# A change to a kernel

A Trainium2 kernel in raw Bass. Each change is traced through the code before it is run; then its result is given, and at the end why.

## The inputs

From the reference program:

~~~python
kernel_name = 'mk_cond_resid_d2_seqx_r8_9a8d7d'
~~~

The reference program's inputs, by name, type and shape:

~~~text
x: float32 [128, 32, 256]
itok_Bx257_0_4111: int32 [128, 257]
itok_B_37_3939: int32 [128]
itok_B_0_7: int32 [128]
fside_8xS_0: float32 [8, 32]
L0_cond_Wq: float32 [256, 256]
L0_cond_Wk: float32 [128, 256]
L0_cond_Wv: float32 [128, 256]
L0_cond_Wo: float32 [256, 256]
L0_cond_q_norm_scale: float32 [32]
L0_cond_k_norm_scale: float32 [32]
L0_cond_k_blocks: float32 [4112, 4, 16, 32]
L0_cond_v_blocks: float32 [4112, 4, 16, 32]
L1_cond_weights: float32 [8, 32, 32]
~~~

## The kernel

This version passes the check below. Parts that the changes do not touch are left out, as marked.

~~~python
from contextlib import ExitStack
import concourse.bass as bass
from concourse import mybir
ALU = mybir.AluOpType
ACT = mybir.ActivationFunctionType
AX = mybir.AxisListType.X
F32 = mybir.dt.float32
BF16 = mybir.dt.bfloat16
I32 = mybir.dt.int32
I16 = mybir.dt.int16
P = 128
B, T, D = 128, 32, 256
G, M, HD = 4, 2, 32
HALF = HD // 2
GH = G * HD
BLOCK = 16
NBLK = 257
CBLK = 16 * NBLK
WINDOW = 128
TILES = B * T // P
SEEN_AT = 7
K_SCATTERS, Q_SCATTERS = 14, 5
BT = P // T
ROW = 2 * GH
PAIR = 2
NR = 80
WIN = PAIR * NR
NSUB = 8
NW = 3
JW = WINDOW // BLOCK + 3
RB = BLOCK // PAIR
RING = 8
LAG = 1
GT = 4
NGRP = TILES // GT
SCALE = float(D) ** -0.5
EPS = 1e-6
BIG = 2.0 ** 100
MISS = 131072.0
MAGIC = 12582912.0
INV2PI = 0.15915494309189535
TWO_PI = (6.28125, 0.00193500518798828125, 3.019915981956753e-07)
HALF_PI = 1.5707963267948966
PI_IN = 3.1415925
CONST_COLS = [("iota", NBLK), ("upos", WIN), ("inv", HALF), ("jwin", JW), ("tcol", 1), ("batch", 1), ("oprow", RB), ("eps", 1),
              ("ident", P), ("dmask", T), ("blk1", P), ("bdm", BT), ("earlier", 5 * P)]
CO = {}
NCONST = 0
# ... lines 49 to 51 left out
def attention_kernel(nc, xT, x, table, p0, p0T, subj, wkvT, wqT, woT, qs, ks, cache, wsub, consts, sel4, out):
    blk_dram = nc.dram_tensor("block_scratch", [B, JW], F32, kind="Internal").ap()
    ws_dram = nc.dram_tensor("subject_scratch", [B, HD * (HD + 1)], F32, kind="Internal").ap()
    merged = nc.dram_tensor("merged_blocks", [B * NW * BLOCK, ROW], F32, kind="Internal").ap()
    mask_dram = nc.dram_tensor("mask_scratch", [TILES, T, BT, WIN], BF16, kind="Internal").ap()
    with ExitStack() as ctx:
        def sb(name, shape, dt=F32):
            return ctx.enter_context(nc.sbuf_tensor(name, shape, dt))
        def sem(name):
            return ctx.enter_context(nc.semaphore(name))
        bank = [ctx.enter_context(nc.psum_tensor(f"bank{i}", [P, 512], F32)) for i in range(8)]
# ... lines 63 to 73 left out
        slot = sb("slot", [P, JW])
# ... lines 75 to 94 left out
        sel9 = sb("sel9", [P, RB + 1])
        gidx = sb("gidx", [NR, 2, B], I32)
        gcur = [sb(f"gcur{i}", [NR, 2, BT], I32) for i in range(2)]
        dabs = sb("dabs", [P, NW, BLOCK])
        sel16 = sb("sel16", [P, BLOCK])
        dst_bt = sb("dst_bt", [P, T])
        sidx = sb("sidx", [P, TILES], I32)
        subj_i = sb("subj_i", [P, 1], I32)
        small_i = sb("small_i", [BT, 2, TILES], I32)
        small = sb("small", [BT, 2, TILES])
        pos = sb("pos", [P, TILES])
        par = sb("par", [P, TILES])
# ... lines 107 to 109 left out
        nlo2 = sb("nlo2", [P, TILES])
        mrow = sb("mrow", [P, TILES, PAIR, NR], BF16)
        trig = sb("trig", [P, 5, TILES, HALF])
        ang, kk, red, sn, cs = (trig[:, i, :, :] for i in range(5))
        minus_sn = ang
        ccss = {w: (sb(f"cc_{w}", [P, TILES, HD]), sb(f"ss_{w}", [P, TILES, HD])) for w in "kq"}
        mask = [sb(f"mask{i}", [P, BT, WIN], BF16) for i in range(2)]
        wsg = sb("wsg", [P, TILES, HD + 1])
        sq = sb("sq", [P, 2, GT * 2 * GH])
        ra = sb("ra", [P, 2, GT * 2 * GH])
        ssum = sb("ssum", [P, 2, GT * 8])
        rms = sb("rms", [P, 2, GT * 8])
        rin = sb("rin", [P, 2, GT * 8])
        nrm_rb = sb("nrm_rb", [P, 2, 2, GT * 2 * GH])
        nrm, rb = nrm_rb[:, 0, :, :], nrm_rb[:, 1, :, :]
        wall = ra[:, :, :].rearrange("p k n -> p (k n)")[:, 0:HD * (HD + 1)]
        qT = sb("qT", [P, TILES, M, P])
        kv_all = sb("kv_all", [P, RING, PAIR, 2, GH])
        kv = [kv_all[:, i, :, :, :] for i in range(RING)]
        blk_st = [nrm_rb[:, :, :, :].rearrange("p a k n -> p (a k n)"),
                  kv_all[:, :, :, :, :].rearrange("p r a b c -> p (r a b c)")]
        qbd = [sb(f"qbd{i}", [P, BT, M, P]) for i in range(2)]
        tflat = trig[:, :, :, :].rearrange("p a t d -> p (a t d)")
        kT, sm, pr = ([tflat[:, (2 * a + i) * 2 * WIN:(2 * a + i + 1) * 2 * WIN].rearrange("p (m w) -> p m w", m=2)
                       for i in range(2)] for a in range(3))
        nmax = [sb(f"nmax{i}", [P, M]) for i in range(2)]
        pT = [sb(f"pT{i}", [P, PAIR, M, P]) for i in range(2)]
        rsum = [sb(f"rsum{i}", [P, BT * M]) for i in range(2)]
        rinv = sb("rinv", [P, BT * M])
        rdiag = rb[:, 0, 0:256].rearrange("p (a t) -> p a t", t=T)
        oT = rb[:, 0, 256:512].rearrange("p (m b t) -> p m b t", m=M, b=BT)
        rbc = rb[:, 0, 512:768].rearrange("p (a t) -> p a t", t=T)
        xin = [a[:, 0:D] for a in (tab, junk)]
        x1 = [nrm[:, i, 0:D] for i in range(2)]
        ob = [nrm[:, i, D:2 * D] for i in range(2)]
        wbd = [sb(f"wbd{i}", [P, BT, HD]) for i in range(2)]
        def c(name):
            return cst[:, CO[name][0]:CO[name][1]]
        ident = c("ident")
        cst_in = sem("cst_in")
        idx_in = sem("idx_in")
# ... lines 151 to 185 left out
        proj_done = sem("proj_done")
        sq_done = sem("sq_done")
        ss_done = sem("ss_done")
        rms_done = sem("rms_done")
        rin_done = sem("rin_done")
        nrm_done = sem("nrm_done")
        vcopy = sem("vcopy")
        ra_done = sem("ra_done")
        rb_done = sem("rb_done")
        rope_done = sem("rope_done")
        qt_ps = sem("qt_ps")
        qt_done = sem("qt_done")
        scat = sem("scat")
        old_in = [sem(f"old_in{i}") for i in range(RING)]
        win_in = [sem(f"win_in{i}") for i in range(RING)]
        gcur_done = sem("gcur_done")
        pool_passed = sem("pool_passed")
        dve_passed = sem("dve_passed")
        kt_ps = sem("kt_ps")
        kt_done = sem("kt_done")
        s_done = sem("s_done")
        sm_done = sem("sm_done")
        exp_done = sem("exp_done")
        pt_ps = sem("pt_ps")
        pt_done = sem("pt_done")
        pv_done = sem("pv_done")
        rinv_done = sem("rinv_done")
        rdiag_done = sem("rdiag_done")
        r_done = sem("r_done")
        rbc_done = sem("rbc_done")
        on_done = sem("on_done")
# ... lines 217 to 225 left out
        NB1 = 2 * NGRP
        proj_bank = [(bank[a], bank[a + 1]) for a in (0, 2, 6)]
        def alone(eng, sem_):
            eng.sem_inc(sem_, 1)
        def sizes(cnt):
            heads = G if cnt < NGRP else 2 * G
            return cnt % 2, "k" if cnt < NGRP else "q", heads, GT * heads * HD, cnt % NGRP
        def rope_a(eng, cnt):
            k, w, heads, n, grp = sizes(cnt)
            eng.wait_ge(nrm_done, cnt + 1)
            if cnt >= 2:
                eng.wait_ge(rope_done, cnt - 1)
            a = nrm[:, k, 0:n].rearrange("p (t h d) -> p t h d", t=GT, h=heads)
            cc = ccss[w][0][:, grp * GT:(grp + 1) * GT, :].rearrange("p t (o d) -> p t o d", o=1)\
                .broadcast_to([P, GT, heads, HD])
            eng.tensor_tensor(ra[:, k, 0:n].rearrange("p (t h d) -> p t h d", t=GT, h=heads), a, cc, ALU.mult)\
                .then_inc(ra_done, 1)
        def runs(emit):
            def driver(eng):
                emit(0, True, False)
                with eng.Fori(1, B // 8 - 1) as it:
                    emit(it, False, False)
                emit(B // 8 - 1, False, True)
            return driver
        @block.sync
        def _(sp):
# ... lines 252 to 255 left out
            def load_xt(grp):
                sp.dma_start(qT[:, grp * GT:(grp + 1) * GT, :, :], xT[:, grp * GT:(grp + 1) * GT, :, :]).then_inc(xt_in[grp], 16)
# ... lines 258 to 269 left out
            for q in range(BT):
                sp.dma_start(wsg[q * HD:(q + 1) * HD, :, :],
                             ws_dram.rearrange("(i q) (c e) -> q c i e", q=BT, c=HD)[q]).then_inc(ws_in, 16)
            sp.wait_ge(blk_out[0], 16)
            for grp in range(6, NGRP):
                load_xt(grp)
            sp.wait_ge(mask_out, 16 * BT)
            def load_mask(tile, k):
                for g in range(G):
                    sp.dma_start(mask[k][g * T:(g + 1) * T, :, :].rearrange("t q w -> t (q w)"),
                                 mask_dram[bass.ds(tile, 1), :, :, :].rearrange("i t q w -> (i t) (q w)"))\
                        .then_inc(mask_in[k], 16)
            def load_x(tile, k):
                sp.dma_start(xin[k][:, :], x[bass.ts(tile, P), :]).then_inc(x_in[k], 16)
            def store(tile, k):
                sp.wait_ge(ob_done, tile + 1)
                sp.dma_start(out[bass.ts(tile, P), :], ob[k][:, :]).then_inc(o_out[k], 16)
            def step(it, first, last_):
                for k in range(2):
                    tile = it * 2 + k
                    if not first:
                        store(tile - 2, k)
                    if not last_:
                        sp.wait_ge(sm_done, tile * 4 + 4)
                        load_mask(tile + 2, k)
                    if not (first and k == 0 or last_ and k == 1):
                        sp.wait_ge(x1_done, tile)
                        load_x(tile + 1, 1 - k)
# ... lines 298 to 306 left out
        def _(pool):
# ... lines 308 to 315 left out
            def fetch_blocks(i, w):
                pool.indirect_dma_start(blk_st[i], None, cache.rearrange("(r a) c -> r (a c)", a=BLOCK),
                                        bass.IndirectOffsetOnAxis(ap=blk_i[:, w:w + 1], axis=0),
                                        bounds_check=CBLK - 1, oob_is_err=False).then_inc(blk_in[i], 16)
            def store_blocks(i, w):
                pool.wait_ge(blk_in[i], 16)
                pool.dma_start(merged.rearrange("(b w o) c -> b w (o c)", w=NW, o=BLOCK)[:, w, :], blk_st[i])\
                    .then_inc(blk_out[w], 16)
# ... lines 324 to 328 left out
            def tables(w, sc_):
                cc, ss = ccss[w]
                lo_b, hi_b = (sc_[:, h * HALF:(h + 1) * HALF].rearrange("p (o d) -> p o d", o=1)
                              .broadcast_to([P, TILES, HALF]) for h in range(2))
                pool.tensor_tensor(cc[:, :, 0:HALF], cs[:, :, :], lo_b, ALU.mult)
                pool.tensor_tensor(cc[:, :, HALF:HD], cs[:, :, :], hi_b, ALU.mult)
                pool.tensor_tensor(ss[:, :, 0:HALF], minus_sn[:, :, :], hi_b, ALU.mult)
                pool.tensor_tensor(ss[:, :, HALF:HD], sn[:, :, :], lo_b, ALU.mult).then_inc(rope_rdy, 1)
# ... lines 337 to 342 left out
            def scatter(i):
                if i % GT == 0:
                    pool.wait_ge(rope_done, i // GT + 1)
                    pool.wait_ge(vcopy, 2 * (i // GT) + 2)
                pool.indirect_dma_start(merged, bass.IndirectOffsetOnAxis(ap=sidx[:, i:i + 1], axis=0), kvn[:, i, :], None,
                                        bounds_check=B * NW * BLOCK - 1, oob_is_err=False).then_inc(scat, 16)
            for w in range(NW):
# ... lines 350 to 352 left out
            goals = [K_SCATTERS + Q_SCATTERS * grp // 2 for grp in range(NGRP)]
            for grp, start in enumerate([0] + goals[:-1]):
                for i in range(start, min(goals[grp], TILES)):
                    scatter(i)
# ... lines 357 to 359 left out
            def gather_old(index, k):
                pool.indirect_dma_start(kv[k][0:NR, :, :, :].rearrange("p a b c -> p (a b c)"), None,
                                        cache.rearrange("(r a) c -> r (a c)", a=PAIR),
                                        bass.IndirectOffsetOnAxis(ap=index, axis=0),
                                        bounds_check=CBLK * RB - 1, oob_is_err=False).then_inc(old_in[k], 16)
            def gather_new(index, k):
                pool.indirect_dma_start(kv[k][0:NR, :, :, :].rearrange("p a b c -> p (a b c)"), None,
                                        merged.rearrange("(r a) c -> r (a c)", a=PAIR),
                                        bass.IndirectOffsetOnAxis(ap=index, axis=0),
                                        bounds_check=B * NW * RB - 1, oob_is_err=False).then_inc(win_in[k], 16)
            pool.wait_ge(gidx_rdy, 1)
            pool.wait_ge(zeroed, 8)
            for n in range(4):
                gather_old(gidx[:, 0, n:n + 1], n)
            pool.wait_ge(scat, 16 * TILES)
            for n in range(RING - LAG):
                pool.wait_ge(old_in[n], 16)
                gather_new(gidx[:, 1, n:n + 1], n)
                if n + 4 < RING:
                    gather_old(gidx[:, 0, n + 4:n + 5], n + 4)
            def step(it, first, last_):
                for k in range(2):
                    tile = it * 2 + k
                    if not last_:
                        pool.wait_ge(gcur_done, tile + 1)
                    for j in range(4):
                        if not last_:
                            pool.wait_ge(pv_done, tile * 4 + (j + 1))
                            alone(pool, pool_passed)
                            gather_old(gcur[k][:, 0, j:j + 1], 4 * k + j)
                        if last_ and (k == 1 or j >= LAG):
                            continue
                        kn, jn = (k, j - LAG) if j >= LAG else (1 - k, j + 4 - LAG)
                        pool.wait_ge(old_in[4 * kn + jn], 16 * (it + (1 if kn > k else 2)))
                        alone(pool, pool_passed)
                        gather_new(gidx[:, 1, 4 + jn:5 + jn] if first and kn > k else gcur[kn][:, 1, jn:jn + 1], 4 * kn + jn)
            runs(step)(pool)
        @block.scalar
        def _(act):
            act.dma_start(small_i[:, 0, :], p0T).then_inc(small_in, 16)
            act.dma_start(sel4_sb[:, :], sel4).then_inc(small_in, 16)
            act.dma_start(wkv[:, :, :], wkvT.rearrange("(c p) n -> p c n", p=P)).then_inc(w_in, 16)
            act.dma_start(wq[:, :, :], wqT.rearrange("(c p) n -> p c n", p=P)).then_inc(w_in, 16)
            act.dma_start(wo[:, :, :], woT.rearrange("(m p) n -> p m n", p=P)).then_inc(w_in, 16)
            act.dma_start(qs_sb[:, :], qs.partition_broadcast(P)).then_inc(w_in, 16)
            act.dma_start(ks_sb[:, :], ks.partition_broadcast(P)).then_inc(w_in, 16)
            u2 = c("upos").rearrange("p (e n) -> p e n", e=PAIR)
            NLOW = WINDOW // PAIR
            def masks(tiles):
                for i in tiles:
                    nc.scalar.activation(mrow[:, i, :, 0:NLOW], u2[:, :, 0:NLOW], ACT.Relu, bias=lo[:, i:i + 1], scale=-BIG)
                    nc.scalar.activation(mrow[:, i, :, NLOW:NR], u2[:, :, NLOW:NR], ACT.Relu, bias=hi[:, i:i + 1], scale=BIG)\
                        .then_inc(mrow_rdy, 1)
            def store_masks():
                act.wait_ge(mrow_rdy, TILES)
                for q in range(BT):
                    act.dma_start(mask_dram[:, :, q, :].rearrange("i t w -> t i w"),
                                  mrow[q * T:(q + 1) * T, :, :, :].rearrange("p i e n -> p i (e n)")).then_inc(mask_out, 16)
            act.wait_ge(cst_in, 16)
            act.wait_ge(bounds_rdy, 1)
            masks(range(0, 8))
            act.wait_ge(ang_rdy, 1)
            nc.scalar.activation(sn[:, :, :], red[:, :, :], ACT.Sin).then_inc(sin_done, 1)
            act.wait_ge(ang_rdy, 2)
            nc.scalar.activation(cs[:, :, :], kk[:, :, :], ACT.Sin).then_inc(sin_done, 1)
            nc.scalar.activation(minus_sn[:, :, :], red[:, :, :], ACT.Sin, scale=-1.0).then_inc(sin_done, 1)
            def root(grp_cnt, k, n):
                act.wait_ge(ss_done, grp_cnt + 1)
                nc.scalar.activation(rms[:, k, 0:n], ssum[:, k, 0:n], ACT.Sqrt, bias=c("eps"), scale=1.0 / HD)\
                    .then_inc(rms_done, 1)
            def squares(cnt):
                k = cnt % 2
                for h in range(2):
                    act.wait_ge(proj_done, cnt * 2 + (h + 1))
                    if h == 0 and cnt >= 2:
                        act.wait_ge(ss_done, cnt - 1)
                    ps = proj_bank[cnt % 3][h]
                    src = ps[:, :].rearrange("p (t n) -> p t n", t=2)
                    if cnt == SEEN_AT // GT and h == 0:
                        act.wait_ge(found_ps, 1)
                    if cnt < NGRP:
                        nc.scalar.activation(sq[:, k, h * 2 * GH:(h + 1) * 2 * GH].rearrange("p (t n) -> p t n", t=2),
                                             src[:, :, 0:GH], ACT.Square).then_inc(sq_done, 1)
                        nc.scalar.activation(kvn[:, slice(cnt * GT + 2 * h, cnt * GT + 2 * h + 2), GH:ROW], src[:, :, GH:2 * GH], ACT.Copy)\
                            .then_inc(vcopy, 1)
                    else:
                        nc.scalar.activation(sq[:, k, h * 4 * GH:(h + 1) * 4 * GH], ps[:, :], ACT.Square)\
                            .then_inc(sq_done, 1)
            def evac(grp):
                for h in range(2):
                    act.wait_ge(qt_ps, 2 * grp + h + 1)
                    nc.scalar.activation(qT[:, slice(grp * GT + 2 * h, grp * GT + 2 * h + 2), :, :].rearrange("p t m q -> p (t m q)"),
                                         bank[4 + h][:, :], ACT.Copy).then_inc(qt_done, 1)
            def clear_kv(i):
                act.wait_ge(blk_out[1], 16)
                act.wait_ge(blk_out[2], 16)
                zero = c("iota")[64:P, 0:1].broadcast_to([P - 64, RING // 4 * PAIR * ROW])
                nc.scalar.activation(kv_all[64:P, i * RING // 4:(i + 1) * RING // 4, :, :, :].rearrange("p r a b c -> p (r a b c)"),
                                     zero, ACT.Copy).then_inc(zeroed, 1)
            squares(0)
            squares(1)
            masks(range(8, 14))
            for cnt in range(2 * NGRP):
                if cnt >= 2:
                    squares(cnt)
                if cnt < 6:
                    masks(range(14 + 3 * cnt, 17 + 3 * cnt))
                elif cnt == 6:
                    store_masks()
                if 8 <= cnt < 12:
                    clear_kv(cnt - 8)
                root(cnt, cnt % 2, GT * G if cnt < NGRP else GT * 2 * G)
                if cnt >= NGRP + 3:
                    evac(cnt - NGRP - 3)
            for grp in range(NGRP - 3, NGRP):
                evac(grp)
            def kt_evac(m, k):
                act.wait_ge(kt_ps, m + 1)
                nc.scalar.activation(kT[k][:, :, :].rearrange("p b (e n) -> p (b e) n", e=PAIR),
                                     bank[4][:, :].rearrange("p (b n) -> p b n", b=4)[:, :, 0:NR],
                                     ACT.Copy).then_inc(kt_done, 1)
            def make_qbd(tile, k, g):
                nc.scalar.activation(qbd[k][g * HD:(g + 1) * HD, :, :, g * T:(g + 1) * T],
                                     qT[g * HD:(g + 1) * HD, bass.ds(tile, 1), :, :].rearrange(
                                         "p o m (q t) -> p (o q) m t", q=BT), ACT.Copy, scale=-1.0).then_inc(qbd_done, 1)
            act.wait_ge(zeroed, 8)
            act.wait_ge(qt_done, NB1)
            def exps(n, j, waits):
                act.wait_ge(sm_done, n + 1)
                if waits:
                    act.wait_ge(pt_ps, n - 1)
                for m in range(M):
                    col = (j % 4) * M + m
                    ins = nc.scalar.activation(pr[j % 2][:, m, :], sm[j % 2][:, m, :], ACT.Exp,
                                               bias=nmax[j % 2][:, m:m + 1], scale=-1.0,
                                               accum_out=rsum[j // 4][:, col:col + 1])
                ins.then_inc(exp_done, 1)
            for g in range(G):
                make_qbd(0, 0, g)
            for g in range(2):
                make_qbd(1, 1, g)
            kt_evac(0, 0)
            exps(0, 0, False)
            def step(it, first, last_):
                for j in range(8):
                    n = it * 8 + j
                    if j % 2 == 0 and not (last_ and j == 6):
                        if not (first and j == 0):
                            act.wait_ge(s_done, n)
                        kt_evac(it * 4 + (j // 2 + 1), (j // 2 + 1) % 2)
                    if not (last_ and j == 7):
                        if j % 4 == 3 and not (first and j == 3):
                            act.wait_ge(rinv_done, it * 2 + (j // 4))
                        exps(n + 1, (j + 1) % 8, not (first and j == 0))
                    ahead = j // 4 + (2 if j % 4 >= 2 else 1)
                    if not (last_ and ahead >= 2):
                        if j % 4 == 2:
                            act.wait_ge(s_done, n + 2)
                        make_qbd(it * 2 + ahead, ahead % 2, (j + 2) % 4)
            runs(step)(act)
        @block.vector
        def _(dve):
            n_chain = [0]
            def link(ins):
                n_chain[0] += 1
                ins.then_inc(chain, 1)
                dve.wait_ge(chain, n_chain[0])
            V = nc.vector
# ... lines 528 to 539 left out
            dve.wait_ge(cst_in, 16)
            link(V.tensor_scalar(slot[:, :], c("jwin"), pra[:, 1:2], 0.0, ALU.add, ALU.max))
            link(V.tensor_scalar(slot[:, :], slot[:, :], float(NBLK - 1), None, ALU.min))
            for j in range(JW):
                link(V.scalar_tensor_tensor(junk[:, :], c("iota"), slot[:, j:j + 1], tab[:, :], ALU.is_equal, ALU.mult,
                                            accum_out=blkw[:, j:j + 1]))
            V.tensor_copy(blk_i[:, :], blkw[:, JW - NW:JW]).then_inc(blk_rdy, 1)
            dve.wait_ge(small_ps, 1)
            ps = bank[4]
            V.tensor_scalar(pos[:, :], ps[:, 0:TILES], c("tcol"), None, ALU.add)
            link(V.tensor_scalar(par[:, :], ps[:, TILES:2 * TILES], 1.0, None, ALU.mult))
# ... lines 551 to 560 left out
            def reduced(dest, shift):
                link(V.tensor_scalar(kk[:, :, :], ang[:, :, :], INV2PI, shift / (2 * 3.141592653589793), ALU.mult, ALU.add))
                link(V.tensor_scalar(kk[:, :, :], kk[:, :, :], MAGIC, None, ALU.add))
                link(V.tensor_scalar(kk[:, :, :], kk[:, :, :], MAGIC, None, ALU.subtract))
                link(V.scalar_tensor_tensor(dest[:, :, :], kk[:, :, :], -TWO_PI[0], ang[:, :, :], ALU.mult, ALU.add))
                link(V.scalar_tensor_tensor(dest[:, :, :], kk[:, :, :], -TWO_PI[1], dest[:, :, :], ALU.mult, ALU.add))
                link(V.scalar_tensor_tensor(dest[:, :, :], kk[:, :, :], -TWO_PI[2], dest[:, :, :], ALU.mult, ALU.add))
# ... lines 568 to 637 left out
            def sums(cnt):
                k, _, heads, n, grp = sizes(cnt)
                dve.wait_ge(sq_done, 2 * cnt + 2)
                V.tensor_reduce(ssum[:, k, 0:GT * heads], sq[:, k, 0:n].rearrange("p (a d) -> p a d", d=HD), AX, ALU.add)\
                    .then_inc(ss_done, 1)
            def invert(cnt):
                k, _, heads, _, _ = sizes(cnt)
                dve.wait_ge(rms_done, cnt + 1)
                V.reciprocal(rin[:, k, 0:GT * heads], rms[:, k, 0:GT * heads]).then_inc(rin_done, 1)
            def norm(cnt):
                k, _, heads, n, grp = sizes(cnt)
                dve.wait_ge(rin_done, cnt + 1)
                for h in range(2):
                    src = proj_bank[cnt % 3][h][:, :].rearrange("p (t a d) -> p t a d", t=2, d=HD)[:, :, 0:heads, :]
                    rv = rin[:, k, h * 2 * heads:(h + 1) * 2 * heads].rearrange("p (t a o) -> p t a o", t=2, o=1)\
                        .broadcast_to([P, 2, heads, HD])
                    ins = V.tensor_tensor(nrm[:, k, h * n // 2:(h + 1) * n // 2].rearrange("p (t a d) -> p t a d", t=2, d=HD),
                                          src, rv, ALU.mult)
                ins.then_inc(nrm_done, 1)
            def rope_b(cnt):
                k, w, heads, n, grp = sizes(cnt)
                if grp == 0:
                    dve.wait_ge(rope_rdy, 1 + cnt // NGRP)
                dve.wait_ge(nrm_done, cnt + 1)
                v4 = nrm[:, k, 0:n].rearrange("p (t a d) -> p t a d", t=GT, d=HD)
                o4 = rb[:, k, 0:n].rearrange("p (t a d) -> p t a d", t=GT, d=HD)
                ss = ccss[w][1][:, grp * GT:(grp + 1) * GT, :].rearrange("p t (o d) -> p t o d", o=1)
                for h in range(2):
                    ins = V.tensor_tensor(o4[:, :, :, h * HALF:(h + 1) * HALF], v4[:, :, :, (1 - h) * HALF:(2 - h) * HALF],
                                          ss[:, :, :, h * HALF:(h + 1) * HALF].broadcast_to([P, GT, heads, HALF]), ALU.mult)
                ins.then_inc(rb_done, 1)
            def roped(cnt):
                k, _, heads, n, grp = sizes(cnt)
                dve.wait_ge(rb_done, cnt + 1)
                dve.wait_ge(ra_done, cnt + 1)
                if cnt < NGRP:
                    dest = kvn[:, grp * GT:(grp + 1) * GT, 0:GH]
                else:
                    if grp >= 2:
                        dve.wait_ge(qt_ps, 2 * grp - 2)
                    dest = qr[:, k, :, :, :].rearrange("p t m q -> p t (m q)")
                V.tensor_tensor(dest, ra[:, k, 0:n].rearrange("p (t n) -> p t n", t=GT),
                                rb[:, k, 0:n].rearrange("p (t n) -> p t n", t=GT), ALU.add).then_inc(rope_done, 1)
            dve.wait_ge(blk_out[0], 16)
            sums(0)
            for cnt in range(2 * NGRP):
# ... lines 684 to 694 left out
                if cnt == 0:
                    dve.wait_ge(dst_ps, 1)
                    V.tensor_copy(sidx[:, :], bank[5][:, 128:128 + TILES]).then_inc(sidx_rdy, 1)
                elif cnt == 4:
                    gather_rows()
                elif cnt == 8:
                    dve.wait_ge(rows_ps, 1)
                    V.tensor_copy(gidx[:, :, :].rearrange("p s b -> p (s b)"), bank[4][0:NR, 0:2 * B]).then_inc(gidx_rdy, 1)
            roped(2 * NGRP - 1)
            def pt_evac(n, k, free):
                dve.wait_ge(pt_ps, n + 1)
                if free is not None:
                    dve.wait_ge(pv_done, free)
                V.tensor_copy(pT[k][0:NR, :, :, :].rearrange("p e m q -> p (e m q)"), bank[2 + k][0:NR, :])\
                    .then_inc(pt_done, 1)
            def diag(tile, k):
                dve.wait_ge(exp_done, tile * 4 + 4)
                V.reciprocal(rinv[:, :], rsum[k][:, :]).then_inc(rinv_done, 1)
                dve.wait_ge(rinv_done, tile + 1)
                V.tensor_tensor(rdiag[:, :, :], c("dmask").rearrange("p (o t) -> p o t", o=1).broadcast_to([P, BT * M, T]),
                                rinv[:, :].rearrange("p (n o) -> p n o", o=1).broadcast_to([P, BT * M, T]), ALU.mult)\
                    .then_inc(rdiag_done, 1)
            def rbc_copy(tile):
                dve.wait_ge(pv_done, tile * 4 + 4)
                dve.wait_ge(r_done, tile + 1)
                V.tensor_copy(rbc[:, :, :].rearrange("p a t -> p (a t)"), bank[5][:, 256:512]).then_inc(rbc_done, 1)
            def normed(tile, k, wait_wo):
                rbc_copy(tile)
                dve.wait_ge(rbc_done, tile + 1)
                if wait_wo:
                    dve.wait_ge(wo_done, tile)
                V.tensor_tensor(oT[:, :, :, :].rearrange("p m b t -> p b m t"),
                                bank[5][:, 0:256].rearrange("p (b m t) -> p b m t", b=BT, m=M),
                                rbc[:, :, :].rearrange("p (b m) t -> p b m t", b=BT), ALU.mult).then_inc(on_done, 1)
            def residual(tile, k, it2):
                dve.wait_ge(wo_done, tile + 1)
                dve.wait_ge(x_in[k], it2)
                V.tensor_tensor(x1[k][:, :], bank[6][:, 0:D], xin[k][:, :], ALU.add).then_inc(x1_done, 1)
            def result(tile, k, stored):
                dve.wait_ge(l1_done, tile + 1)
                if stored is not None:
                    dve.wait_ge(o_out[k], stored)
                V.scalar_tensor_tensor(ob[k][:, :], bank[7][:, 0:D], wsg[:, bass.ds(tile, 1), HD:HD + 1].rearrange("p o d -> p (o d)"),
                                       x1[k][:, :], ALU.add, ALU.add).then_inc(ob_done, 1)
            def masked(n, j, tile_loads, waits):
                if tile_loads is not None:
                    dve.wait_ge(mask_in[j // 4], tile_loads)
                dve.wait_ge(s_done, n + 1)
                if waits:
                    dve.wait_ge(exp_done, n - 1)
                alone(dve, dve_passed)
                for m in range(M):
                    ins = V.tensor_tensor_reduce(out=sm[j % 2][:, m, :], in0=bank[j % 2][:, m * WIN:(m + 1) * WIN],
                                                 in1=mask[j // 4][:, j % 4, :],
                                                 scale=SCALE, scalar=3.0e38, op0=ALU.add, op1=ALU.min,
                                                 accum_out=nmax[j % 2][:, m:m + 1])
                ins.then_inc(sm_done, 1)
            def step(it, first, last_):
                for j in range(8):
                    n = it * 8 + j
                    tl = it * 2 + (j // 4 - 1)
                    tk = (j // 4 + 1) % 2
                    tail = not (first and j < 4)
                    if not (last_ and j == 7):
                        masked(n + 1, (j + 1) % 8, (it * 64 + 64 if j == 3 else it * 64 + 128) if j % 4 == 3 else None,
                               not (first and j == 0))
                    if j % 4 == 1 and not last_:
                        V.tensor_copy(gcur[j // 4][:, :, :], gidx[:, :, bass.ds(it * 8 + (4 * (j // 4) + RING), 4)])\
                            .then_inc(gcur_done, 1)
                    if j % 4 == 3:
                        diag(tl + 1, j // 4)
                    pt_evac(n, j % 2, None if first and j <= 1 else n - 1)
                    if tail and j % 4 == 0:
                        normed(tl, tk, not (first and j == 4))
                    if tail and j % 4 == 1:
                        make_wbd(tl, tk, not (isinstance(it, int) and tl <= 1))
                    if tail and j % 4 == 2:
                        residual(tl, tk, 16 * (it + 1) if j > 4 else 16 * it)
                    if j % 4 == 0 and not (first and j == 0) and not (first and j == 4):
                        result(tl - 1, 1 - tk, None if isinstance(it, int) and it < 2 else 16 * (it - 1))
            def make_wbd(tile, k, used):
                if used:
                    dve.wait_ge(l1_done, tile - 1)
                w = wsg[:, bass.ds(tile, 1), 0:HD].broadcast_to([P, BT, HD])
                m = c("bdm").rearrange("p (q o) -> p q o", o=1).broadcast_to([P, BT, HD])
                V.tensor_tensor(wbd[k][:, :, :], w, m, ALU.mult).then_inc(wbd_done, 1)
            dve.wait_ge(zeroed, 8)
            dve.wait_ge(ws_in, 16 * BT)
            masked(0, 0, 64, False)
            step(0, True, False)
            step(1, False, False)
            with dve.Fori(2, B // 8 - 1) as it:
                step(it, False, False)
            step(B // 8 - 1, False, True)
            tl = TILES - 1
            result(tl - 1, 0, 16 * (TILES // 2 - 1))
            normed(tl, 1, True)
            make_wbd(tl, 1, True)
            residual(tl, 1, 16 * (TILES // 2))
            result(tl, 1, 16 * (TILES // 2 - 1))
        @block.tensor
        def _(pe):
            mm = nc.tensor.matmul
            pe.wait_ge(small_rdy, 1)
            mm(bank[4][:, 0:2 * TILES], sel4_sb[:, :], small[:, :, :].rearrange("q a i -> q (a i)"),
               start=True, stop=True).then_inc(small_ps, 1)
            pe.wait_ge(w_in, 80)
            def project(cnt):
                w = wkv if cnt < NGRP else wq
                pe.wait_ge(xt_in[cnt % NGRP], 16)
                if cnt >= 3:
# ... lines 806 to 815 left out
            def q_transposes(grp, k):
                pe.wait_ge(rope_done, NGRP + grp + 1)
                for h in range(2):
                    if grp >= 1:
                        pe.wait_ge(qt_done, 2 * grp - 1 + h)
                    for t2 in range(2):
                        for m in range(M):
                            ins = nc.tensor.transpose(bank[4 + h][:, (t2 * M + m) * P:(t2 * M + m + 1) * P],
                                                      qr[:, k, 2 * h + t2, m, :], ident)
                    ins.then_inc(qt_ps, 1)
            for cnt in range(2):
                project(cnt)
            pe.wait_ge(same_rdy, 1)
            for w in range(NW):
                for w2 in range(NW):
                    ins = mm(bank[5][:, w * (BLOCK + 1):(w + 1) * (BLOCK + 1)], same[:, w2, w, :], cover[:, w2, :],
                             start=(w2 == 0), stop=(w2 == NW - 1))
            ins.then_inc(lost_ps, 1)
            pe.wait_ge(names_rdy, 1)
            pe.wait_ge(seen_rdy, 1)
            for j in range(JW):
                for w2 in range(NW):
                    ins = mm(bank[4][:, 128 + 3 * j:131 + 3 * j], seen[:, w2, j, :], names[:, w2, :],
                             start=(w2 == 0), stop=(w2 == NW - 1))
            ins.then_inc(found_ps, 1)
            pe.wait_ge(dst_rdy, 1)
            for q in range(BT):
                ins = mm(bank[5][q * T:(q + 1) * T, 128:128 + TILES], dst_bt[:, :],
                         ident.rearrange("p (i q) -> p q i", q=BT)[:, q, :], start=True, stop=True)
            ins.then_inc(dst_ps, 1)
            for cnt in range(2, 2 * NGRP):
                project(cnt)
                if cnt == NGRP - 1:
                    pe.wait_ge(rows_rdy, 1)
                    for s_ in range(2):
                        ins = nc.tensor.transpose(bank[4][0:NR, s_ * B:(s_ + 1) * B], rows[:, s_, :], ident)
                    ins.then_inc(rows_ps, 1)
                if cnt >= NGRP + 3:
                    q_transposes(cnt - NGRP - 3, (cnt - 3) % 2)
            for grp in range(NGRP - 3, NGRP):
                q_transposes(grp, grp % 2)
            def keys_t(slots, landed, free):
                if free is not None:
                    pe.wait_ge(kt_done, free)
                for i, s in enumerate(slots):
                    pe.wait_ge(win_in[s], landed)
                    for e in range(PAIR):
                        ins = nc.tensor.transpose(bank[4][:, (i * PAIR + e) * P:(i * PAIR + e + 1) * P],
                                                  kv[s][:, e, 0, :], ident)
                ins.then_inc(kt_ps, 1)
            def scores(j, n, pair, tile, free):
                pe.wait_ge(kt_done, pair + 1)
                pe.wait_ge(qbd_done, tile * G + G)
                if free is not None:
                    pe.wait_ge(sm_done, free)
                for m in range(M):
                    ins = mm(bank[j % 2][:, m * WIN:(m + 1) * WIN], qbd[(j // 4) % 2][:, j % 4, m, :],
                             kT[(j // 2) % 2][:, j % 2, :], start=True, stop=True)
                ins.then_inc(s_done, 1)
            def pv(n, j, free):
                k = j % 2
                pe.wait_ge(pt_done, n)
                if free is not None:
                    pe.wait_ge(on_done, free)
                for e in range(PAIR):
                    for g in range(G):
                        ins = mm(bank[5][g * HD:(g + 1) * HD, (j % 4) * 64:(j % 4) * 64 + 64],
                                 kv[j][:, e, 1, g * HD:(g + 1) * HD], pT[k][:, e, :, g * T:(g + 1) * T],
                                 start=(e == 0), stop=(e == PAIR - 1))
                ins.then_inc(pv_done, 1)
            def recips(tile, free):
                pe.wait_ge(rdiag_done, tile + 1)
                if free:
                    pe.wait_ge(on_done, tile)
                mm(bank[5][:, 256:512], c("blk1"), rdiag[:, :, :].rearrange("p a t -> p (a t)"),
                   start=True, stop=True).then_inc(r_done, 1)
            def out_proj(tile, free):
                pe.wait_ge(on_done, tile + 1)
                if free:
                    pe.wait_ge(x1_done, tile)
                for m in range(M):
                    ins = mm(bank[6][:, 0:D], oT[:, m, :, :].rearrange("p b t -> p (b t)"), wo[:, m, :],
                             start=(m == 0), stop=(m == M - 1))
                ins.then_inc(wo_done, 1)
            def subject(tile, k, free):
                pe.wait_ge(x1_done, tile + 1)
                pe.wait_ge(wbd_done, tile + 1)
                if free:
                    pe.wait_ge(ob_done, tile)
                mm(bank[7][:, 0:D], wbd[k][:, :, :].rearrange("p a b -> p (a b)"), x1[k][:, :],
                   start=True, stop=True).then_inc(l1_done, 1)
            pe.wait_ge(qt_done, NB1)
            pe.wait_ge(zeroed, 8)
            keys_t((0, 1), 16, None)
            for n in range(2):
                scores(n, n, 0, 0, None)
            def step(it, first, last_):
                for j in range(8):
                    n = it * 8 + j
                    if j % 2 == 0 and not (last_ and j == 6):
                        keys_t(((j + 2) % 8, (j + 3) % 8), 16 * (it + 1) if j < 6 else 16 * (it + 2), it * 4 + (j // 2 + 1))
                    pe.wait_ge(exp_done, n + 1)
                    if not (first and j < 2):
                        pe.wait_ge(pt_done, n - 1)
                    for e in range(PAIR):
                        for m in range(M):
                            ins = nc.tensor.transpose(bank[2 + j % 2][0:NR, (e * M + m) * P:(e * M + m + 1) * P],
                                                      pr[j % 2][:, m, e * NR:(e + 1) * NR], ident)
                    ins.then_inc(pt_ps, 1)
                    tl = it * 2 + (j // 4 - 1)
                    tk = (j // 4 + 1) % 2
                    tail = not (first and j < 4)
                    if j % 4 != 1 and not (first and j == 0):
                        pv(n, (j - 1) % 8, None)
                    if not (last_ and j >= 6):
                        scores((j + 2) % 8, n + 2, it * 4 + (j + 2) // 2, it * 2 + (j + 2) // 4, n + 1)
                    if j % 4 == 1:
                        pv(n, (j - 1) % 8, tl + 1 if tail else None)
                    if tail and j % 4 == 1:
                        out_proj(tl, not (first and j == 5))
                    if j % 4 == 3:
                        if tail:
                            subject(tl, tk, not (first and j == 7))
                        recips(tl + 1, tail)
            runs(step)(pe)
            tl = TILES - 1
            pv(B, 7, None)
            out_proj(tl, True)
            subject(tl, 1, True)
def host_constants():
    import numpy as np
    v = {}
    p = np.arange(P)
    v["iota"] = np.tile(np.arange(NBLK), (P, 1))
    v["upos"] = np.tile((np.arange(PAIR)[:, None] + PAIR * np.arange(NR)[None, :]).ravel(), (P, 1))
    freq = np.float32(1) / np.power(np.float32(10000), np.arange(HALF, dtype=np.float32) / np.float32(HALF))
    v["inv"] = np.tile(freq, (P, 1))
    v["jwin"] = np.tile(np.arange(JW) - WINDOW // BLOCK, (P, 1))
    v["tcol"] = (p % T)[:, None]
    v["batch"] = p[:, None]
    v["oprow"] = np.tile(np.arange(RB), (P, 1))
    v["eps"] = np.full((P, 1), EPS)
    v["ident"] = np.eye(P)
    v["dmask"] = (p % T)[:, None] == np.arange(T)[None, :]
    v["blk1"] = (p // T)[:, None] == (p // HD)[None, :]
    v["bdm"] = (p // T)[:, None] == np.arange(BT)[None, :]
    v["earlier"] = np.concatenate([p[None, :] <= p[:, None]] * 2 + [p[None, :] < p[:, None]] * 3, axis=1)
    consts = np.concatenate([np.asarray(v[n], np.float32) for n, _ in CONST_COLS], axis=1)
    sel4 = (np.arange(BT)[:, None] == (p // T)[None, :]).astype(np.float32)
    return np.ascontiguousarray(consts), sel4
def kernel(x, itok_Bx257_0_4111, itok_B_37_3939, itok_B_0_7, fside_8xS_0, L0_cond_Wq, L0_cond_Wk, L0_cond_Wv,
# ... lines 967 to 981 left out
    ins = {
        "xT": xf.reshape(TILES, P, 2, P).transpose(3, 0, 2, 1), "x": xf, "table": a(itok_Bx257_0_4111), "p0": a(itok_B_37_3939),
        "p0T": a(itok_B_37_3939).reshape(TILES, BT).T, "subj": a(itok_B_0_7),
        "wkvT": wkv, "wqT": wq, "woT": wo, "qs": a(L0_cond_q_norm_scale), "ks": a(L0_cond_k_norm_scale),
        "cache": cache, "wsub": wsub, "consts": consts, "sel4": sel4,
    }
    nc = bacc.Bacc("TRN2", target_bir_lowering=False, num_devices=1)
    arrays, args = {}, []
    for name, v in ins.items():
        v = np.ascontiguousarray(v)
        arrays[f"in_{name}"] = v
        args.append(nc.dram_tensor(f"in_{name}", v.shape, mybir.dt.from_np(v.dtype), kind="ExternalInput").ap())
    out = nc.dram_tensor("out", (B * T, D), F32, kind="ExternalOutput").ap()
# ... lines 995 to 998 left out
~~~

## The check

Each version is built for the chip and then run in the instruction-level simulator with its race detector on. The run must end, and the outputs must be finite and agree with the reference within bounds. A version can fail by a data race, a semaphore race, a deadlock, NaN or inf, wrong values, a read of memory that it has not written, or a refusal by the build. The simulator fills memory that was never written with NaN and refuses most reads of bytes that still belong to an earlier tile.

## Change 1, to the kernel above

~~~diff
--- before.py
+++ after.py
@@ -130,8 +130,9 @@
                   kv_all[:, :, :, :, :].rearrange("p r a b c -> p (r a b c)")]
         qbd = [sb(f"qbd{i}", [P, BT, M, P]) for i in range(2)]
         tflat = trig[:, :, :, :].rearrange("p a t d -> p (a t d)")
-        kT, sm, pr = ([tflat[:, (2 * a + i) * 2 * WIN:(2 * a + i + 1) * 2 * WIN].rearrange("p (m w) -> p m w", m=2)
-                       for i in range(2)] for a in range(3))
+        kT = [tflat[:, i * WIN:(i + 1) * WIN] for i in range(2)]
+        sm, pr = ([tflat[:, (2 * a + i) * M * WIN:(2 * a + i + 1) * M * WIN].rearrange("p (m w) -> p m w", m=M)
+                   for i in range(2)] for a in range(1, 3))
         nmax = [sb(f"nmax{i}", [P, M]) for i in range(2)]
         pT = [sb(f"pT{i}", [P, PAIR, M, P]) for i in range(2)]
         rsum = [sb(f"rsum{i}", [P, BT * M]) for i in range(2)]
@@ -473,10 +474,10 @@
                     evac(cnt - NGRP - 3)
             for grp in range(NGRP - 3, NGRP):
                 evac(grp)
-            def kt_evac(m, k):
-                act.wait_ge(kt_ps, m + 1)
-                nc.scalar.activation(kT[k][:, :, :].rearrange("p b (e n) -> p (b e) n", e=PAIR),
-                                     bank[4][:, :].rearrange("p (b n) -> p b n", b=4)[:, :, 0:NR],
+            def kt_evac(n, k):
+                act.wait_ge(kt_ps, n + 1)
+                nc.scalar.activation(kT[k].rearrange("p (e n) -> p e n", e=PAIR),
+                                     bank[4][:, 0:PAIR * P].rearrange("p (e n) -> p e n", e=PAIR)[:, :, 0:NR],
                                      ACT.Copy).then_inc(kt_done, 1)
             def make_qbd(tile, k, g):
                 nc.scalar.activation(qbd[k][g * HD:(g + 1) * HD, :, :, g * T:(g + 1) * T],
@@ -499,14 +500,14 @@
             for g in range(2):
                 make_qbd(1, 1, g)
             kt_evac(0, 0)
+            kt_evac(1, 1)
             exps(0, 0, False)
             def step(it, first, last_):
                 for j in range(8):
                     n = it * 8 + j
-                    if j % 2 == 0 and not (last_ and j == 6):
-                        if not (first and j == 0):
-                            act.wait_ge(s_done, n)
-                        kt_evac(it * 4 + (j // 2 + 1), (j // 2 + 1) % 2)
+                    if not (last_ and j >= 6):
+                        act.wait_ge(s_done, n + 1)
+                        kt_evac(n + 2, j % 2)
                     if not (last_ and j == 7):
                         if j % 4 == 3 and not (first and j == 3):
                             act.wait_ge(rinv_done, it * 2 + (j // 4))
@@ -854,23 +855,21 @@
                     q_transposes(cnt - NGRP - 3, (cnt - 3) % 2)
             for grp in range(NGRP - 3, NGRP):
                 q_transposes(grp, grp % 2)
-            def keys_t(slots, landed, free):
+            def keys_t(slot, landed, free):
                 if free is not None:
                     pe.wait_ge(kt_done, free)
-                for i, s in enumerate(slots):
-                    pe.wait_ge(win_in[s], landed)
-                    for e in range(PAIR):
-                        ins = nc.tensor.transpose(bank[4][:, (i * PAIR + e) * P:(i * PAIR + e + 1) * P],
-                                                  kv[s][:, e, 0, :], ident)
+                pe.wait_ge(win_in[slot], landed)
+                for e in range(PAIR):
+                    ins = nc.tensor.transpose(bank[4][:, e * P:(e + 1) * P], kv[slot][:, e, 0, :], ident)
                 ins.then_inc(kt_ps, 1)
-            def scores(j, n, pair, tile, free):
-                pe.wait_ge(kt_done, pair + 1)
+            def scores(j, n, tile, free):
+                pe.wait_ge(kt_done, n + 1)
                 pe.wait_ge(qbd_done, tile * G + G)
                 if free is not None:
                     pe.wait_ge(sm_done, free)
                 for m in range(M):
                     ins = mm(bank[j % 2][:, m * WIN:(m + 1) * WIN], qbd[(j // 4) % 2][:, j % 4, m, :],
-                             kT[(j // 2) % 2][:, j % 2, :], start=True, stop=True)
+                             kT[j % 2][:, :], start=True, stop=True)
                 ins.then_inc(s_done, 1)
             def pv(n, j, free):
                 k = j % 2
@@ -906,14 +905,14 @@
                    start=True, stop=True).then_inc(l1_done, 1)
             pe.wait_ge(qt_done, NB1)
             pe.wait_ge(zeroed, 8)
-            keys_t((0, 1), 16, None)
             for n in range(2):
-                scores(n, n, 0, 0, None)
+                keys_t(n, 16, n if n else None)
+                scores(n, n, 0, None)
             def step(it, first, last_):
                 for j in range(8):
                     n = it * 8 + j
-                    if j % 2 == 0 and not (last_ and j == 6):
-                        keys_t(((j + 2) % 8, (j + 3) % 8), 16 * (it + 1) if j < 6 else 16 * (it + 2), it * 4 + (j // 2 + 1))
+                    if not (last_ and j >= 6):
+                        keys_t((j + 2) % 8, 16 * (it + 1) if j < 6 else 16 * (it + 2), n + 2)
                     pe.wait_ge(exp_done, n + 1)
                     if not (first and j < 2):
                         pe.wait_ge(pt_done, n - 1)
@@ -928,7 +927,7 @@
                     if j % 4 != 1 and not (first and j == 0):
                         pv(n, (j - 1) % 8, None)
                     if not (last_ and j >= 6):
-                        scores((j + 2) % 8, n + 2, it * 4 + (j + 2) // 2, it * 2 + (j + 2) // 4, n + 1)
+                        scores((j + 2) % 8, n + 2, it * 2 + (j + 2) // 4, n + 1)
                     if j % 4 == 1:
                         pv(n, (j - 1) % 8, tl + 1 if tail else None)
                     if tail and j % 4 == 1:
~~~

### Trace

1. Hunks in order.
   - Views: `kT` becomes two [128,160] slices of `tflat`, columns 0-160 and 160-320. `sm` and `pr` come from `range(1, 3)`.
   - ACT `kt_evac`: reads 2×80 columns of bank 4, writes one block's `kT[k]`, increments `kt_done`.
   - ACT prologue: adds `kt_evac(1, 1)`.
   - ACT step: evacuates block n+2 at every j, after `s_done >= n+1`.
   - PE `keys_t`: one slot, two transposes into bank 4 columns 0-256, one `kt_ps`.
   - PE `scores`: waits `kt_done >= n+1`, reads `kT[j % 2]`.
   - PE prologue: keys and scores alternate for n = 0, 1.
   - PE step: `keys_t((j + 2) % 8, ..., n + 2)` at every j but the last two of the last trip. The `scores` call drops its pair argument.

2. Views. M = 2 and WIN = 160, so `sm` starts at 2·320 = 640 and 960, and `pr` at 1280 and 1600, ending at 1920. These are the old columns. `trig` has 5·32·16 = 2560 columns. The old `kT` filled 0-640; the new one fills 0-320, inside slab 0 (`ang`/`minus_sn`, 512 columns). Does a late Pool read of `minus_sn` meet the new write? ACT first waits `qt_done >= NB1`. That follows q transposes, which wait on q's `rope_done`, which follows `rope_rdy` 2, signalled after both Pool table sets. Were the four Pool operations complete before that signal? They are elementwise on the same partitions, so each Q7 core handles its own shares in order, and the last one's completion joins all cores. Closed.

3. Shapes. `kT[k].rearrange("p (e n) -> p e n", e=2)` gives [128,2,80]. The bank 4 view is [128,2,128] cut to 80, so it is also [128,2,80]. Each score matmul has moving operand [128,160] and output [128,160] at columns m·160, at most 320 fp32 in one bank. Transposes remain [128,128] fp32. ACT may read PSUM and write SBUF fp32. All 256 bank columns behind the evacuation are written by the two transposes before it.

4. Prologue by hand.
   - PE `keys_t(0, 16, None)` waits `win_in[0] >= 16`, then `kt_ps` = 1.
   - `scores(0)` waits `kt_done >= 1` and `qbd_done >= 4`. ACT has made four `make_qbd(0, ...)` before `kt_evac(0, 0)`, which waits `kt_ps >= 1`, so both arrive.
   - `keys_t(1, 16, 1)` waits `kt_done >= 1`, so evacuation 0 has read bank 4 before it is overwritten. `kt_ps` = 2.
   - ACT `kt_evac(1, 1)` waits 2 and gives `kt_done` = 2; `scores(1)` waits 2.
   - ACT reaches `exps(0)` after that. It needs `sm_done` 1, from DVE `masked(0)`, which needs only `s_done` 1. No cycle.

5. First trip, n = 0. PE `keys_t(2, 16, 2)` has `kt_done` = 2 already, and `kt_ps` becomes 3. ACT waits `s_done >= 1`, then `kt_ps >= 3`, and writes `kT[0]`. Is block 0's `kT[0]` still being read? `scores(0)` was its last reader, and its second matmul carries the increment to 1. The TensorE page of the Trainium skill states that matmuls complete in program order, so the first is finished too. PE `scores(2)` waits `kt_done >= 3` and reads `kT[0]`, parity right. At n = 1, evacuation of block 3 into `kT[1]` waits `s_done >= 2`. Closed.

6. Middle trip, it = 5, j = 6, n = 46. PE `keys_t(0, 16*7, 48)` concerns block 48, slot 0, its seventh fill (blocks 0, 8, ..., 48), so 112 is right. `kt_done >= 48` means block 47 has left bank 4. At j = 7, slot 1 is block 49, also the seventh fill. At j = 0, slot 2 is block 42, the sixth fill, 16·6. ACT n = 46 waits `s_done >= 47` and `kt_ps >= 49`. `scores(0, 48, 12, 47)` waits `kt_done >= 49`, `qbd_done >= 52` and `sm_done >= 47`, the last freeing bank 0 from block 46.

7. Last trip, it = 15. j = 0 to 5 emits blocks 122 to 127; both engines skip j = 6 and 7. Each engine has 2 + 15·8 + 6 = 128 events, equal on both sides. Slot 7 waits 16·16. Pool fills it seven-first-step style through `j - LAG` and finally in the last step at k = 0, j = 0, giving sixteen fills.

8. Could ACT's more frequent wait for PE create a cycle? ACT step n needs `keys_t(n+2)`, at the head of PE step n, hence PE step n-1 finished.
   - PE step n-1 needs `exp_done >= n`, from `exps(n-1)` in ACT step n-2; `kt_done >= n+2`, from ACT step n-1's leading evacuation; and `sm_done >= n`, from DVE `masked(n-1)`.
   - At j = 1, `pv` and `out_proj` need `on_done`, which DVE produces at step j = 0 after `pt_ps`, `pv_done` and `r_done`, all earlier on PE.
   - At j = 3, `subject` needs `x1_done` and `wbd_done` from DVE steps 2 and 1; `recips` needs `rdiag_done`, whose `exp_done` bound comes from the preceding ACT step. DVE's preceding `masked` there needs scores already issued in the preceding PE step.
   - ACT `make_qbd` at j % 4 == 2 waits `s_done >= n+2`, from PE step n-1, whose key was evacuated in ACT step n-1.
   Every edge points backwards.

9. Pool against PE. Block m's new gather needs `pv_done >= m-6`; `keys_t(m)` runs at PE step m-2, well after `pv` of block m-7. Block 7 needs `pv_done >= 1`, issued at PE step 1, against its key at step 5. Overwriting a slot waits for that block's `pv_done`, and its transposes precede that matmul in PE order. The next `win_in` increment also follows PE's preceding wait through the same chain, so no two fills can meet one wait ambiguously.

10. Did a removed wait order anything else? Old ACT waited `s_done >= n` at even j; now it waits n+1 at every j through 5 of the last trip. `exps` retains `sm_done`, `pt_ps` and `rinv_done`. `make_qbd` retains its wait before overwriting `qbd`. Banks 0-3 and 5-7 keep their guards. `project` and `gather_rows` are partly left out; their printed calls precede this phase and are not altered.

11. Weighing: no fault was found. The riskiest accesses are single-buffered bank 4, closed by `pe.wait_ge(kt_done, free)` with n+2, and the rewrite of `kT[j%2]`, closed by `act.wait_ge(s_done, n + 1)`. The counts meet in the prologue, middle and tail, so the forecast is a pass.

Verdict before the run: it passes the check (chance of passing: 95 in 100).

### Result

The version failed with a data race.

~~~text
RaceCondition: Single-core race (core 0)
WRITE(gcur0) without proper synchronization with prior op READ(gcur0) that updates win_in3 to 32, but this WRITE only waited on win_in3 >= 16.
Prior Instruction I-473 :  PL DMACopy out=[dt.float32@kv_all_set+1536:[[4096, 80], [1, 512]]] in=[dt.float32@merged_blocks_set:[[512, 3072], [1, 512]], dt.int32@gcur0_set+7:[[8, 80], [1, 1]], R[Pool_val_3071_471]] queue=qPoolDynamic mode=Copy oob_is_err=False cce_op=AluOpType.bypass single_packet=False ant_dge_precooked=False  update:S[win_in3]+=16
Current Instruction I-1716 : DVE TensorCopy out=[dt.int32@gcur0_set:[[8, 80], [1, 8]]] in=[dt.int32@gidx_set+16:[[256, 80], [128, 2], [1, 4]]]  update:S[gcur_done]++1
~~~

## Trying a fix

The prior line is Pool's `gather_new` reading `gcur0` at element 7, row 1 column 3: block 11, slot 3, raising `win_in3` to 32. The current line is DVE's `tensor_copy` into `gcur[0]` from `gidx` column 16, so `it` = 1, `j` = 1, n = 9. Before that copy DVE runs `masked(10)`, which waits `s_done >= 11`. Formerly PE step 8 fetched keys 10 and 11 together, so `scores(10)` followed `win_in[3] >= 32`. The new `keys_t((j + 2) % 8, ...)` waits for slot 3 only in step 9, after `scores(10)`. The copy must follow `scores(11)`, hence `masked(11)`, at `j` = 2. The same line covers `gcur[1]`: slot 7's keys move to `j` = 5, so its copy needs `j` = 6. Moving the copy reuses that chain, without another wait.

~~~diff
--- before.py
+++ after.py
@@ -760,5 +760,5 @@
                         masked(n + 1, (j + 1) % 8, (it * 64 + 64 if j == 3 else it * 64 + 128) if j % 4 == 3 else None,
                                not (first and j == 0))
-                    if j % 4 == 1 and not last_:
+                    if j % 4 == 2 and not last_:
                         V.tensor_copy(gcur[j // 4][:, :, :], gidx[:, :, bass.ds(it * 8 + (4 * (j // 4) + RING), 4)])\
                             .then_inc(gcur_done, 1)
~~~

At j = 2 and 6, `masked(n + 1)` waits for scores whose PE predecessor is the `win_in` wait of slot 3 or 7, so all readers of `gcur` have landed. The column arithmetic uses `j // 4` and is unchanged. The new risk is a later `gcur_done`: it needs PE steps up to j = 1 or 5, whose blocks Pool gathered before that wait, so no cycle appears. A second race hidden behind the first remains possible. Chance of passing: 90 in 100.

The patched version passed the check.

The pass confirms that the copy at `j % 4 == 2` has the ordering which the check wants for both `gcur` tiles; it was not run on a chip. It cures the fault and keeps per-block keys. `gcur_done` now follows one more `masked`, and row 0, though its reads end earlier, is still copied together with row 1.

## Why change 1 failed

The rule comes from the code and the message: an index tile may be overwritten only after the last DMA that reads it has completed. The DMA page of the Trainium skill makes the full semaphore count the proof of that.

DVE's copy has no wait of its own for those DMAs. Before the change the paired `keys_t` protected it: one `kt_ps` stood for both slots, so the first block's scores also proved the second block's gather complete.

A chip could fetch block 19's rows for block 11; how often was not measured.

The trace in hindsight. Step 10 went wrong. It asked "Did a removed wait order anything else?" but followed only ACT's own waits and the bank guards, never the second slot's `win_in` wait inside the paired `keys_t`. Step 9 traced Pool against PE, and only for `kv` slots; no step visited `V.tensor_copy(gcur[j // 4][:, :, :], ...)`. The printed lines sufficed: following each `gcur` column from its last `gather_new` to the next copy shows the gap. Step 11 carried the gap into the forecast: its list of the riskiest accesses leaves `gcur` out.

Step 4 also says `masked(0)` "needs only `s_done` 1"; it also waits `mask_in`, and DVE waits `zeroed` and `ws_in` first. That does not alter the result. Step 7 says that Pool fills slot 7 "through `j - LAG`", but that expression never exceeds 2 in a tile. Every fill of slot 7 comes from `j + 4 - LAG` at k = 0, j = 0, once per trip, so the sixteen fills stand. Step 9's `pv_done >= m-6` is too broad: the prologue fills blocks 0 to 6 without a `pv_done` wait, and the last trip skips that wait, so block 127's new gather follows only `pv_done >= 120`, which is m-7. That still frees slot 7 from block 119, so the step's conclusion about the `kv` slots stands.

To carry over. When a change splits a step that waited for two DMA slots into one per slot, list every buffer whose reuse relied on the second slot's wait, including the index tiles those DMAs read, and recheck every overwrite of such a buffer, on whichever engine it runs, against the buffer's last reader.
